# A change to a kernel

A Trainium2 kernel in Tile for eight cores. Each change is traced through the code before it is run; then its result is given, and at the end why.

## The inputs

From the reference program:

~~~python
kernel_name = 'mk_rec_standalone_d1_rec_9885f0'
~~~

The reference program's inputs, by name, type and shape, before any split over the cores:

~~~text
r_inputs: bfloat16 [4096, 201, 64]
L0_rec_att_bn_gamma: bfloat16 [192]
L0_rec_att_bn_beta: bfloat16 [192]
L0_rec_att_bn_mean: bfloat16 [192]
L0_rec_att_bn_var: bfloat16 [192]
L0_rec_att_W1: bfloat16 [192, 128]
L0_rec_att_b1: bfloat16 [128]
L0_rec_att_W2: bfloat16 [128, 64]
L0_rec_att_b2: bfloat16 [64]
L0_rec_att_W3: bfloat16 [64, 1]
L0_rec_att_b3: bfloat16 [1]
L0_rec_din_bn_gamma: bfloat16 [128]
L0_rec_din_bn_beta: bfloat16 [128]
L0_rec_din_bn_mean: bfloat16 [128]
L0_rec_din_bn_var: bfloat16 [128]
L0_rec_din_W1: bfloat16 [128, 200]
L0_rec_din_b1: bfloat16 [200]
L0_rec_din_W2: bfloat16 [200, 80]
L0_rec_din_b2: bfloat16 [80]
L0_rec_f_W: bfloat16 [80, 1]
L0_rec_f_b: bfloat16 [1]
~~~

## The kernel

This version passes the check below.

~~~python
import concourse.tile as tile
from concourse import bass, mybir
from concourse import dve_ops
BF = mybir.dt.bfloat16
F32 = mybir.dt.float32
ALU = mybir.AluOpType
ACTF = mybir.ActivationFunctionType
NB = 512
BLK = 32
NBLK = NB // BLK
SL = 50
IB = 25
NI = NBLK * IB
CH = 4
NCH = NI // CH
EPS = 0.001
SLOPE = 0.0003
def input_shard_spec():
    return {"r_inputs": (("core_a", "core_b", "hbm"), None, None)}
def kernel(tc, ins, outs):
    nc = tc.nc
    x = ins["r_inputs"]
    P = {k[len("L0_rec_"):]: v for k, v in ins.items() if k != "r_inputs"}
    out = outs[0]
    PE = mybir.EngineType.PE
    from contextlib import ExitStack
    with ExitStack() as es:
        es.enter_context(nc.allow_non_contiguous_dma(reason="small parameter vectors"))
        es.enter_context(nc.allow_low_precision(reason="bf16 activations"))
        cst = es.enter_context(tc.sbuf_pool(name="cst", bufs=1))
        xnp = es.enter_context(tc.sbuf_pool(name="xn", bufs=NBLK))
        xtp = es.enter_context(tc.sbuf_pool(name="xt", bufs=6))
        h1p = es.enter_context(tc.sbuf_pool(name="h1", bufs=4))
        h2p = es.enter_context(tc.sbuf_pool(name="h2", bufs=6))
        aip = es.enter_context(tc.sbuf_pool(name="ai", bufs=2))
        map_ = es.enter_context(tc.sbuf_pool(name="ma", bufs=2))
        pl1 = es.enter_context(tc.psum_pool(name="pl1", bufs=2))
        pl2 = es.enter_context(tc.psum_pool(name="pl2", bufs=2))
        pz = es.enter_context(tc.psum_pool(name="pz", bufs=1))
        pw = es.enter_context(tc.psum_pool(name="pw", bufs=1))
        news = cst.tile([128, 4, 64], BF, name="news")
        nc.scalar.dma_start(out=news[:], in_=x[:, 200, :].rearrange("(n p) d -> p n d", p=128))
        w1 = cst.tile([64, 3, 128], BF, name="w1")
        nc.scalar.dma_start(out=w1[:], in_=P["att_W1"].rearrange("(c p) h -> p c h", p=64))
        av = cst.tile([64, 4, 3], BF, name="av")
        for q, n in enumerate(("gamma", "beta", "mean", "var")):
            eng = nc.scalar if q % 2 else nc.gpsimd
            eng.dma_start(out=av[:, q, :], in_=P["att_bn_" + n].rearrange("(c p) -> p c", p=64))
        b1 = cst.tile([128, 1], BF, name="b1")
        nc.gpsimd.dma_start(out=b1[:], in_=P["att_b1"].rearrange("(p o) -> p o", o=1))
        w2 = cst.tile([128, 64], BF, name="w2")
        nc.scalar.dma_start(out=w2[:], in_=P["att_W2"][:, :])
        b2 = cst.tile([128, 1], BF, name="b2")
        w3 = cst.tile([128, 2], BF, name="w3")
        nc.vector.memset(w3[:], 0.0)
        for r in range(2):
            nc.gpsimd.dma_start(out=b2[r * 64:(r + 1) * 64, :], in_=P["att_b2"].rearrange("(p o) -> p o", o=1))
            nc.gpsimd.dma_start(out=w3[r * 64:(r + 1) * 64, r:r + 1], in_=P["att_W3"][:, :])
        b3 = cst.tile([128, 1], BF, name="b3")
        nc.gpsimd.dma_start(out=b3[:], in_=P["att_b3"].rearrange("(o q) -> o q", o=1).to_broadcast([128, 1]))
        xn, xt = [None] * NBLK, [None] * NBLK
        def load(k):
            t = xnp.tile([128, SL * 64], BF, name="xn")
            nc.sync.dma_start(
                out=t[:], in_=x[k * BLK:(k + 1) * BLK, 0:200, :].rearrange("b (j s) d -> b j (s d)", j=4))
            xn[k] = t
        def flip(k):
            t = xtp.tile([128, IB, 128], BF, name="xt")
            nc.sync.dma_start_transpose(out=t[:], in_=xn[k][:])
            xt[k] = t
        load(0)
        load(1)
        ident = cst.tile([128, 128], BF, name="ident")
        nc.gpsimd.memset(ident[:], 1.0)
        nc.gpsimd.affine_select(out=ident[:], in_=ident[:], compare_op=ALU.is_equal, fill=0.0, base=0,
                                pattern=[[-1, 128]], channel_multiplier=1)
        mask = cst.tile([128, BLK], BF, name="mask")
        nc.gpsimd.memset(mask[:], 1.0)
        nc.gpsimd.affine_select(out=mask[:], in_=mask[:], compare_op=ALU.is_ge, fill=0.0, base=0,
                                pattern=[[-4, BLK]], channel_multiplier=1)
        nc.gpsimd.affine_select(out=mask[:], in_=mask[:], compare_op=ALU.is_ge, fill=0.0, base=3,
                                pattern=[[4, BLK]], channel_multiplier=-1)
        i32 = cst.tile([128, 32], F32, name="i32")
        nc.vector.tensor_reduce(out=i32[:], in_=ident[:].rearrange("p (q b) -> p b q", q=4), op=ALU.add,
                                axis=mybir.AxisListType.X)
        ind = cst.tile([128, CH, 32, 4], BF, name="ind")
        for i in range(CH):
            nc.vector.tensor_copy(out=ind[:, i, :, :], in_=i32[:].unsqueeze(2).to_broadcast([128, 32, 4]))
        half = cst.tile([128, 3], F32, name="half")
        nc.gpsimd.memset(half[:], -0.5)
        ve = cst.tile([64, 3], F32, name="ve")
        nc.gpsimd.tensor_scalar(out=ve[:], in0=av[:, 3, :], scalar1=EPS, scalar2=1.0, op0=ALU.add, op1=ALU.mult)
        sc = cst.tile([64, 3], F32, name="sc")
        nc.gpsimd.tensor_tensor(out=sc[:], in0=ve[:], in1=half[0:64, :], op=ALU.pow)
        nc.vector.tensor_mul(out=sc[:], in0=sc[:], in1=av[:, 0, :])
        sh = cst.tile([64, 3], F32, name="sh")
        nc.vector.tensor_mul(out=sh[:], in0=sc[:], in1=av[:, 2, :])
        nc.vector.tensor_sub(out=sh[:], in0=av[:, 1, :], in1=sh[:])
        w1f = cst.tile([64, 3, 128], F32, name="w1f")
        nc.vector.tensor_copy(out=w1f[:], in_=w1[:])
        ws_ = cst.tile([64, 3, 128], F32, name="ws_")
        for c in range(3):
            nc.vector.tensor_scalar(out=ws_[:, c, :], in0=w1f[:, c, :], scalar1=sc[:, c:c + 1], scalar2=None, op0=ALU.mult)
        aw = cst.tile([128, 128], BF, name="aw")
        bw = cst.tile([64, 128], BF, name="bw")
        nc.vector.tensor_sub(out=aw[0:64, :], in0=ws_[:, 0, :], in1=ws_[:, 1, :])
        nc.vector.tensor_add(out=bw[:], in0=ws_[:, 1, :], in1=ws_[:, 2, :])
        nc.gpsimd.dma_start(out=aw[64:128, :], in_=aw[0:64, :])
        b2f = cst.tile([128, 1], F32, name="b2f")
        nc.vector.tensor_copy(out=b2f[:], in_=b2[:])
        b3f = cst.tile([128, 1], F32, name="b3f")
        nc.vector.tensor_copy(out=b3f[:], in_=b3[:])
        newst = cst.tile([64, NB], BF, name="newst")
        pn = pl2.tile([64, NB], BF, name="p2")
        for n in range(4):
            nc.tensor.transpose(pn[:, n * 128:(n + 1) * 128], news[:, n, :], ident[:])
        nc.vector.tensor_copy(out=newst[:], in_=pn[:])
        pc0 = pz.tile([128, 1], F32, name="z")
        for c in range(3):
            nc.tensor.matmul(pc0[:], w1f[:, c, :], sh[:, c:c + 1], start=c == 0, stop=c == 2)
        const = cst.tile([128, 1], F32, name="const")
        nc.vector.tensor_add(out=const[:], in0=pc0[:], in1=b1[:])
        pc = pl2.tile([128, NB], F32, name="p2")
        nc.tensor.matmul(pc[:], bw[:], newst[:], start=True, stop=True)
        cc = cst.tile([128, NB], F32, name="cc")
        nc.vector.tensor_scalar(out=cc[:], in0=pc[:], scalar1=const[:, 0:1], scalar2=None, op0=ALU.add)
        ccx = cst.tile([128, NBLK, BLK, 4], F32, name="ccx")
        for k in range(NBLK):
            (nc.vector if k < 2 else nc.gpsimd).tensor_copy(
                out=ccx[:, k, :, :], in_=cc[:, k * BLK:(k + 1) * BLK].unsqueeze(2).to_broadcast([128, BLK, 4]))
        chl = cst.tile([128, NBLK, 4, BLK], BF, name="chl")
        ccv = cc[:].rearrange("h (k b) -> h k b", b=BLK)
        for r in range(2):
            nc.vector.tensor_copy(out=chl[:, :, 2 * r, :], in_=ccv)
            nc.vector.tensor_sub(out=chl[:, :, 2 * r + 1, :], in0=ccv, in1=chl[:, :, 2 * r, :])
        ce = cst.tile([128, NBLK, 128], BF, name="ce")
        for g in range(2):
            pe_ = pl1.tile([128, 8, 128], BF, name="p1")
            for k in range(8):
                nc.tensor.transpose(pe_[:, k, :], chl[:, g * 8 + k, :, :].rearrange("h a b -> h (a b)"), ident[:])
            nc.vector.tensor_copy(out=ce[:, g * 8:(g + 1) * 8, :], in_=pe_[:])
        flip(0)
        for k in range(2, NBLK):
            load(k)
            flip(k - 1)
        flip(NBLK - 1)
        dv = cst.tile([64, 4, 2], BF, name="dv")
        for q, n in enumerate(("gamma", "beta", "mean", "var")):
            nc.gpsimd.dma_start(out=dv[:, q, :], in_=P["din_bn_" + n].rearrange("(c p) -> p c", p=64))
        d1 = cst.tile([64, 2, 200], BF, name="d1")
        nc.gpsimd.dma_start(out=d1[:], in_=P["din_W1"].rearrange("(c p) h -> p c h", p=64))
        db1 = cst.tile([100, 2], BF, name="db1")
        nc.gpsimd.dma_start(out=db1[:], in_=P["din_b1"].rearrange("(c p) -> p c", p=100))
        d2 = cst.tile([100, 2, 80], BF, name="d2")
        nc.gpsimd.dma_start(out=d2[:], in_=P["din_W2"].rearrange("(c p) h -> p c h", p=100))
        db2 = cst.tile([80, 1], BF, name="db2")
        nc.gpsimd.dma_start(out=db2[:], in_=P["din_b2"].rearrange("(p o) -> p o", o=1))
        fw = cst.tile([80, 1], BF, name="fw")
        nc.gpsimd.dma_start(out=fw[:], in_=P["f_W"][:, :])
        fb = cst.tile([1, 1], BF, name="fb")
        nc.gpsimd.dma_start(out=fb[:], in_=P["f_b"].rearrange("(p o) -> p o", o=1))
        dve_ = cst.tile([64, 2], F32, name="dve_")
        nc.gpsimd.tensor_scalar(out=dve_[:], in0=dv[:, 3, :], scalar1=EPS, scalar2=1.0, op0=ALU.add, op1=ALU.mult)
        dsc = cst.tile([64, 2], F32, name="dsc")
        nc.gpsimd.tensor_tensor(out=dsc[:], in0=dve_[:], in1=half[0:64, 0:2], op=ALU.pow)
        nc.gpsimd.tensor_mul(out=dsc[:], in0=dsc[:], in1=dv[:, 0, :])
        dsh = cst.tile([64, 2], F32, name="dsh")
        nc.gpsimd.tensor_mul(out=dsh[:], in0=dsc[:], in1=dv[:, 2, :])
        nc.gpsimd.tensor_sub(out=dsh[:], in0=dv[:, 1, :], in1=dsh[:])
        d1f = cst.tile([64, 2, 200], F32, name="d1f")
        nc.gpsimd.tensor_copy(out=d1f[:], in_=d1[:])
        du = cst.tile([128, 200], BF, name="du")
        dn = cst.tile([64, 200], BF, name="dn")
        nc.gpsimd.tensor_scalar(out=du[0:64, :], in0=d1[:, 0, :], scalar1=dsc[:, 0:1], scalar2=1.0, op0=ALU.mult, op1=ALU.mult)
        nc.gpsimd.tensor_scalar(out=dn[:], in0=d1[:, 1, :], scalar1=dsc[:, 1:2], scalar2=1.0, op0=ALU.mult, op1=ALU.mult)
        nc.gpsimd.dma_start(out=du[64:128, :], in_=du[0:64, :])
        ust = cst.tile([128, NB], BF, name="ust")
        h1s, h2s = {}, {}
        zt, mas, wst = {}, {}, {}
        def segs(c):
            i = c * CH
            while i < (c + 1) * CH:
                k = i // IB
                e = min((c + 1) * CH, (k + 1) * IB)
                yield k, i - k * IB, e - i, i - c * CH
                i = e
        def l1(c):
            p = pl1.tile([128, 2, CH * 128], F32, name="p1")
            onact = c % 3 == 2
            for k, i0, n, o in segs(c):
                for r in range(2):
                    rs = slice(r * 64, (r + 1) * 64)
                    dst = p[:, r, o * 128:(o + n) * 128]
                    nc.tensor.matmul(dst, aw[rs, :], xt[k][rs, i0:i0 + n, :], start=True, stop=not onact)
                if onact:
                    for r in range(2):
                        rs = slice(r * 64, (r + 1) * 64)
                        dst = p[:, r, o * 128:(o + n) * 128]
                        nc.tensor.matmul(dst, ce[rs, k, :], ind[rs, 0:n, :, :], start=False, stop=True)
            h = h1p.tile([128, 2, CH * 128], BF, name="h1")
            if onact:
                nc.scalar.activation(out=h[:], in_=p[:], func=ACTF.Relu)
            else:
                for k, i0, n, o in segs(c):
                    sl = slice(o * 128, (o + n) * 128)
                    ss = list(segs(c))
                    rr = [slice(0, 2)] if len(ss) == 1 else [slice(0, 1), slice(1, 2)]
                    for r in rr:
                        m = (r.stop - r.start) * n
                        nc.vector.custom_op(
                            dve_ops.TENSOR_ADD_SAT,
                            out=h[:, r, sl].rearrange("p r (i q) -> p (r i) q", q=128),
                            in0=p[:, r, sl].rearrange("p r (i q) -> p (r i) q", q=128),
                            in1=ccx[:, k, :, :].rearrange("h b j -> h (b j)").unsqueeze(1).to_broadcast([128, m, 128]),
                            s0=3.4028234663852886e38, s1=0.0)
            h1s[c] = h
        def l2(c):
            p = pl2.tile([128, CH * 128], F32, name="p2")
            for r in range(2):
                nc.tensor.matmul(p[r * 64:(r + 1) * 64, :], w2[:], h1s[c][:, r, :], start=True, stop=True)
            h = h2p.tile([128, CH * 128], BF, name="h2")
            nc.scalar.activation(out=h[:], in_=p[:], func=ACTF.Relu, bias=b2f[:, 0:1])
            h2s[c] = h
        def l3(gi):
            k, i = divmod(gi, IB)
            c, o = divmod(gi, CH)
            if i == 0:
                zt[k] = pz.tile([128, SL], F32, name="z")
            nc.tensor.matmul(zt[k][:, 2 * i:2 * i + 2], h2s[c][:, o * 128:(o + 1) * 128], w3[:], start=True, stop=True)
            if i == IB - 1:
                a = aip.tile([128, SL], F32, name="ai")
                nc.scalar.activation(out=a[:], in_=zt[k][:], func=ACTF.Sigmoid, bias=b3f[:, 0:1])
                m = map_.tile([128, SL, BLK], BF, name="ma")
                nc.gpsimd.tensor_tensor(out=m[:], in0=mask[:].unsqueeze(1).to_broadcast([128, SL, BLK]),
                                        in1=a[:].unsqueeze(2).to_broadcast([128, SL, BLK]), op=ALU.mult)
                mas[k] = m
        def wsum(k, i):
            if i == 0:
                wst[k] = pw.tile([128, 2, BLK], F32, name="w")
            w = wst[k]
            nc.tensor.matmul(w[:], xn[k][:, i * 128:(i + 1) * 128], mas[k][:, 2 * i:2 * i + 2, :],
                             start=i == 0, stop=i == IB - 1)
            if i == IB - 1:
                for r in range(2):
                    rs = slice(r * 64, (r + 1) * 64)
                    nc.vector.tensor_copy(out=ust[rs, k * BLK:(k + 1) * BLK], in_=w[rs, r, :])
        G = 2
        zp = wp = 0
        ready = {}
        rnd = 0
        with tc.manual_schedule(engines={PE, mybir.EngineType.Activation, mybir.EngineType.DVE}):
            while wp < NI:
                g = rnd * G
                for c in range(g, g + G):
                    if c < NCH:
                        l1(c)
                for c in range(g - G, g):
                    if 0 <= c < NCH:
                        l2(c)
                n = 0
                while zp < NI and zp // CH < g - G and n < 12:
                    l3(zp)
                    zp += 1
                    n += 1
                    if zp % IB == 0:
                        ready[zp // IB - 1] = rnd
                        break
                n = 0
                while wp < NI and ready.get(wp // IB, rnd) + 2 < rnd and n < 12:
                    wsum(*divmod(wp, IB))
                    wp += 1
                    n += 1
                    if wp % IB == 0:
                        break
                rnd += 1
        pb = pz.tile([100, 2], F32, name="z")
        for m in range(2):
            for c in range(2):
                nc.tensor.matmul(pb[:, m:m + 1], d1f[:, c, m * 100:(m + 1) * 100], dsh[:, c:c + 1], start=c == 0, stop=c == 1)
        bd1 = cst.tile([100, 2], F32, name="bd1")
        nc.vector.tensor_add(out=bd1[:], in0=pb[:], in1=db1[:])
        bd2 = cst.tile([80, 1], F32, name="bd2")
        nc.vector.tensor_copy(out=bd2[:], in_=db2[:])
        fbf = cst.tile([1, 1], F32, name="fbf")
        nc.vector.tensor_copy(out=fbf[:], in_=fb[:])
        a1 = cst.tile([100, 2, NB], BF, name="a1")
        t1 = cst.tile([100, 2, NB], F32, name="t1")
        for m in range(2):
            pd = pl2.tile([100, NB], F32, name="p2")
            ms = slice(m * 100, (m + 1) * 100)
            nc.tensor.matmul(pd[:], du[:, ms], ust[:], start=True, stop=False)
            nc.tensor.matmul(pd[:], dn[:, ms], newst[:], start=False, stop=True)
            nc.scalar.activation(out=t1[:, m, :], in_=pd[:], func=ACTF.Identity, bias=bd1[:, m:m + 1])
            nc.vector.scalar_tensor_tensor(out=a1[:, m, :], in0=t1[:, m, :], scalar=SLOPE, in1=t1[:, m, :],
                                           op0=ALU.mult, op1=ALU.max)
        pd2 = pw.tile([80, NB], F32, name="w")
        for m in range(2):
            nc.tensor.matmul(pd2[:], d2[:, m, :], a1[:, m, :], start=m == 0, stop=m == 1)
        t2 = cst.tile([80, NB], F32, name="t2")
        nc.scalar.activation(out=t2[:], in_=pd2[:], func=ACTF.Identity, bias=bd2[:, 0:1])
        a2 = cst.tile([80, NB], BF, name="a2")
        nc.vector.scalar_tensor_tensor(out=a2[:], in0=t2[:], scalar=SLOPE, in1=t2[:], op0=ALU.mult, op1=ALU.max)
        pd3 = pz.tile([1, NB], F32, name="z")
        nc.tensor.matmul(pd3[:], fw[:], a2[:], start=True, stop=True)
        y = cst.tile([1, NB], BF, name="y")
        nc.scalar.activation(out=y[:], in_=pd3[:], func=ACTF.Sigmoid, bias=fbf[:, 0:1])
        every = cst.tile([1, 8, NB], BF, name="every")
        with tc.collective(replica_groups=[list(range(8))], shared_outs=[every[:]], sems=1) as co:
            (recv,) = co.sems
            inc = co.remote_dma_broadcast_einops(every[:], y[:], remote_sem=recv, repeat="R p f -> S p R f")
            co.wait_inc(recv, inc, acquire=[every[:]])
        nc.sync.dma_start(out=out[:, :].rearrange("(p f) o -> p (f o)", p=1), in_=every[:].rearrange("p r f -> p (r f)"))
~~~

## The check

Each version is built for the chip and then run in the instruction-level simulator with its race detector on. The run must end, and the outputs must be finite and agree with the reference within bounds. A version can fail by a data race, a semaphore race, a deadlock, NaN or inf, wrong values, a read of memory that it has not written, or a refusal by the build. The simulator fills memory that was never written with NaN and refuses most reads of bytes that still belong to an earlier tile. Tile gives a tile its slot at its first write; tiles of one tag take their slots in the order in which the code first writes them, while other ready work may be reordered; a deadlock over slots is found when the kernel is built.

## Change 1, to the kernel above

~~~diff
--- before.py
+++ after.py
@@ -1,3 +1,4 @@
+from contextlib import ExitStack
 import concourse.tile as tile
 from concourse import bass, mybir
 from concourse import dve_ops
@@ -5,6 +6,7 @@
 F32 = mybir.dt.float32
 ALU = mybir.AluOpType
 ACTF = mybir.ActivationFunctionType
+ENG = mybir.EngineType
 NB = 512
 BLK = 32
 NBLK = NB // BLK
@@ -13,156 +15,183 @@
 NI = NBLK * IB
 CH = 4
 NCH = NI // CH
+G = 2
 EPS = 0.001
 SLOPE = 0.0003
+XTB = 7
+BIG = 3.4028234663852886e38
 def input_shard_spec():
     return {"r_inputs": (("core_a", "core_b", "hbm"), None, None)}
+def col(v):
+    return v.rearrange("(p o) -> p o", o=1)
 def kernel(tc, ins, outs):
     nc = tc.nc
     x = ins["r_inputs"]
     P = {k[len("L0_rec_"):]: v for k, v in ins.items() if k != "r_inputs"}
     out = outs[0]
-    PE = mybir.EngineType.PE
-    from contextlib import ExitStack
     with ExitStack() as es:
         es.enter_context(nc.allow_non_contiguous_dma(reason="small parameter vectors"))
         es.enter_context(nc.allow_low_precision(reason="bf16 activations"))
         cst = es.enter_context(tc.sbuf_pool(name="cst", bufs=1))
-        xnp = es.enter_context(tc.sbuf_pool(name="xn", bufs=NBLK))
-        xtp = es.enter_context(tc.sbuf_pool(name="xt", bufs=6))
-        h1p = es.enter_context(tc.sbuf_pool(name="h1", bufs=4))
-        h2p = es.enter_context(tc.sbuf_pool(name="h2", bufs=6))
+        xnp = es.enter_context(tc.sbuf_pool(name="xn", bufs=11))
+        xtp = es.enter_context(tc.sbuf_pool(name="xt", bufs=XTB))
+        h1p = es.enter_context(tc.sbuf_pool(name="h1", bufs=5))
+        h2p = es.enter_context(tc.sbuf_pool(name="h2", bufs=4))
         aip = es.enter_context(tc.sbuf_pool(name="ai", bufs=2))
-        map_ = es.enter_context(tc.sbuf_pool(name="ma", bufs=2))
-        pl1 = es.enter_context(tc.psum_pool(name="pl1", bufs=2))
-        pl2 = es.enter_context(tc.psum_pool(name="pl2", bufs=2))
-        pz = es.enter_context(tc.psum_pool(name="pz", bufs=1))
-        pw = es.enter_context(tc.psum_pool(name="pw", bufs=1))
+        map_ = es.enter_context(tc.sbuf_pool(name="ma", bufs=3))
+        psp = es.enter_context(tc.psum_pool(name="psp", bufs=1))
+        p1 = psp.tile([128, 4, 512], F32, name="p1")
+        p2 = psp.tile([128, 2, 512], F32, name="p2")
+        zw = psp.tile([128, 2, 512], F32, name="zw")
+        xn, xt = [None] * NBLK, [None] * NBLK
+        def xsrc(k):
+            return x[k * BLK:(k + 1) * BLK, 0:200, :].rearrange("b (j s) d -> b j (s d)", j=4)
+        xt[0] = xtp.tile([128, IB, 128], BF, name="xt")
+        xn[0] = xnp.tile([128, SL * 64], BF, name="xn")
+        cuts = [0, 8, 16, 25]
+        for a, b in zip(cuts, cuts[1:]):
+            nc.sync.dma_start(out=xn[0][:, a * 128:b * 128], in_=xsrc(0)[:, :, a * 128:b * 128])
+        def load(k):
+            xn[k] = xnp.tile([128, SL * 64], BF, name="xn")
+            nc.sync.dma_start(out=xn[k][:], in_=xsrc(k))
+        def flip(k):
+            xt[k] = xtp.tile([128, IB, 128], BF, name="xt")
+            nc.sync.dma_start_transpose(out=xt[k][:], in_=xn[k][:])
+        vr = cst.tile([4, 192], BF, name="vr")
+        w1 = cst.tile([128, 3, 128], BF, name="w1")
         news = cst.tile([128, 4, 64], BF, name="news")
+        nc.scalar.dma_start(out=vr[3:4, :], in_=P["att_bn_var"].rearrange("(o p) -> o p", o=1))
+        nc.gpsimd.dma_start(out=vr[0:1, :], in_=P["att_bn_gamma"].rearrange("(o p) -> o p", o=1))
+        nc.scalar.dma_start(out=w1[0:64], in_=P["att_W1"].rearrange("(c p) h -> p c h", p=64))
+        nc.gpsimd.dma_start(out=vr[1:2, :], in_=P["att_bn_beta"].rearrange("(o p) -> o p", o=1))
+        nc.scalar.dma_start(out=w1[64:128], in_=P["att_W1"].rearrange("(c p) h -> p c h", p=64))
+        nc.gpsimd.dma_start(out=vr[2:3, :], in_=P["att_bn_mean"].rearrange("(o p) -> o p", o=1))
         nc.scalar.dma_start(out=news[:], in_=x[:, 200, :].rearrange("(n p) d -> p n d", p=128))
-        w1 = cst.tile([64, 3, 128], BF, name="w1")
-        nc.scalar.dma_start(out=w1[:], in_=P["att_W1"].rearrange("(c p) h -> p c h", p=64))
-        av = cst.tile([64, 4, 3], BF, name="av")
-        for q, n in enumerate(("gamma", "beta", "mean", "var")):
-            eng = nc.scalar if q % 2 else nc.gpsimd
-            eng.dma_start(out=av[:, q, :], in_=P["att_bn_" + n].rearrange("(c p) -> p c", p=64))
+        nc.scalar.preload_act_table_set("sigmoid_and_others")
+        load(1)
+        load(2)
         b1 = cst.tile([128, 1], BF, name="b1")
-        nc.gpsimd.dma_start(out=b1[:], in_=P["att_b1"].rearrange("(p o) -> p o", o=1))
+        nc.scalar.dma_start(out=b1[:], in_=col(P["att_b1"]))
         w2 = cst.tile([128, 64], BF, name="w2")
         nc.scalar.dma_start(out=w2[:], in_=P["att_W2"][:, :])
         b2 = cst.tile([128, 1], BF, name="b2")
-        w3 = cst.tile([128, 2], BF, name="w3")
-        nc.vector.memset(w3[:], 0.0)
+        w3 = cst.tile([128, 1], BF, name="w3")
         for r in range(2):
-            nc.gpsimd.dma_start(out=b2[r * 64:(r + 1) * 64, :], in_=P["att_b2"].rearrange("(p o) -> p o", o=1))
-            nc.gpsimd.dma_start(out=w3[r * 64:(r + 1) * 64, r:r + 1], in_=P["att_W3"][:, :])
+            nc.scalar.dma_start(out=b2[r * 64:(r + 1) * 64, :], in_=col(P["att_b2"]))
+            nc.scalar.dma_start(out=w3[r * 64:(r + 1) * 64, :], in_=P["att_W3"][:, :])
         b3 = cst.tile([128, 1], BF, name="b3")
-        nc.gpsimd.dma_start(out=b3[:], in_=P["att_b3"].rearrange("(o q) -> o q", o=1).to_broadcast([128, 1]))
-        xn, xt = [None] * NBLK, [None] * NBLK
-        def load(k):
-            t = xnp.tile([128, SL * 64], BF, name="xn")
-            nc.sync.dma_start(
-                out=t[:], in_=x[k * BLK:(k + 1) * BLK, 0:200, :].rearrange("b (j s) d -> b j (s d)", j=4))
-            xn[k] = t
-        def flip(k):
-            t = xtp.tile([128, IB, 128], BF, name="xt")
-            nc.sync.dma_start_transpose(out=t[:], in_=xn[k][:])
-            xt[k] = t
-        load(0)
-        load(1)
+        nc.scalar.dma_start(out=b3[:], in_=P["att_b3"].rearrange("(o q) -> o q", o=1).to_broadcast([128, 1]))
+        flip(1)
+        for k in range(3, XTB):
+            load(k)
+            flip(k - 1)
         ident = cst.tile([128, 128], BF, name="ident")
-        nc.gpsimd.memset(ident[:], 1.0)
+        nc.vector.memset(ident[:], 1.0)
         nc.gpsimd.affine_select(out=ident[:], in_=ident[:], compare_op=ALU.is_equal, fill=0.0, base=0,
                                 pattern=[[-1, 128]], channel_multiplier=1)
-        mask = cst.tile([128, BLK], BF, name="mask")
-        nc.gpsimd.memset(mask[:], 1.0)
-        nc.gpsimd.affine_select(out=mask[:], in_=mask[:], compare_op=ALU.is_ge, fill=0.0, base=0,
-                                pattern=[[-4, BLK]], channel_multiplier=1)
-        nc.gpsimd.affine_select(out=mask[:], in_=mask[:], compare_op=ALU.is_ge, fill=0.0, base=3,
-                                pattern=[[4, BLK]], channel_multiplier=-1)
+        half = cst.tile([128, 3], F32, name="half")
+        nc.vector.memset(half[:], -0.5)
+        mask = cst.tile([128, 16], BF, name="mask")
+        nc.vector.memset(mask[:], 1.0)
+        for q, (a, b) in enumerate(zip(cuts, cuts[1:])):
+            for (c0, c1, bank, eng) in ((a, min(b, a + 8), q, q % 2), (a + 8, b, 3, 1)):
+                if c1 <= c0:
+                    continue
+                pt = p1[:, bank, :].bitcast(BF).rearrange("p (i q) -> p i q", q=128)
+                for i in range(c0, c1):
+                    nc.tensor.transpose(pt[:, i - c0, :], xn[0][:, i * 128:(i + 1) * 128], ident[:])
+                if eng:
+                    nc.scalar.copy(out=xt[0][:, c0:c1, :], in_=pt[:, 0:c1 - c0, :])
+                else:
+                    nc.vector.tensor_copy(out=xt[0][:, c0:c1, :], in_=pt[:, 0:c1 - c0, :])
+        pv = zw[:, 0, 0:64].bitcast(BF)
+        for c in range(3):
+            for r in range(2):
+                nc.tensor.transpose(pv[r * 64:(r + 1) * 64, 4 * c:4 * c + 4], vr[:, c * 64:(c + 1) * 64],
+                                    ident[0:4, 0:4])
+        av = cst.tile([128, 3, 4], F32, name="av")
+        nc.vector.tensor_copy(out=av[:], in_=pv[:, 0:12].rearrange("p (c q) -> p c q", q=4))
+        ve = cst.tile([128, 3], F32, name="ve")
+        nc.vector.tensor_scalar(out=ve[:], in0=av[:, :, 3], scalar1=EPS, scalar2=None, op0=ALU.add)
+        sc = cst.tile([128, 3], F32, name="sc")
+        nc.gpsimd.tensor_tensor(out=sc[:], in0=ve[:], in1=half[:], op=ALU.pow)
+        nc.vector.tensor_mul(out=sc[:], in0=sc[:], in1=av[:, :, 0])
+        tb = cst.tile([128, 128], F32, name="tb")
+        nc.vector.tensor_scalar(out=tb[:], in0=w1[:, 1, :], scalar1=sc[:, 1:2], scalar2=None, op0=ALU.mult)
+        aw = cst.tile([128, 128], BF, name="aw")
+        nc.vector.scalar_tensor_tensor(out=aw[:], in0=w1[:, 0, :], scalar=sc[:, 0:1], in1=tb[:], op0=ALU.mult, op1=ALU.subtract)
+        bw = cst.tile([64, 128], BF, name="bw")
+        nc.vector.scalar_tensor_tensor(out=bw[:], in0=w1[0:64, 2, :], scalar=sc[0:64, 2:3], in1=tb[0:64, :], op0=ALU.mult, op1=ALU.add)
+        sh = cst.tile([128, 3], F32, name="sh")
+        nc.vector.tensor_mul(out=sh[:], in0=sc[:], in1=av[:, :, 2])
+        nc.vector.tensor_sub(out=sh[:], in0=av[:, :, 1], in1=sh[:])
+        w1f = cst.tile([64, 3, 128], F32, name="w1f")
+        nc.gpsimd.tensor_copy(out=w1f[:], in_=w1[0:64])
+        newst = cst.tile([64, NB], BF, name="newst")
+        pn = p2[0:64, 0, 0:256].bitcast(BF)
+        for n in range(4):
+            nc.tensor.transpose(pn[:, n * 128:(n + 1) * 128], news[:, n, :], ident[:])
+        nc.vector.tensor_copy(out=newst[:], in_=pn)
+        pc0 = zw[:, 1, 0:1]
+        for c in range(3):
+            nc.tensor.matmul(pc0, w1f[:, c, :], sh[0:64, c:c + 1], start=c == 0, stop=c == 2)
+        const = cst.tile([128, 1], F32, name="const")
+        nc.vector.tensor_add(out=const[:], in0=pc0, in1=b1[:])
+        pc = p2[:, 1, :]
+        nc.tensor.matmul(pc, bw[:], newst[:], start=True, stop=True)
+        ccx = cst.tile([128, NBLK, BLK, 4], F32, name="ccx")
+        pcv = pc.rearrange("h (k b) -> h k b", b=BLK)
+        nc.vector.tensor_scalar(out=ccx[:, 0], in0=pcv[:, 0, :].unsqueeze(2).to_broadcast([128, BLK, 4]),
+                                scalar1=const[:, 0:1], scalar2=None, op0=ALU.add)
+        nc.scalar.activation(out=ccx[:, 1:].rearrange("h k b j -> h (k b) j"),
+                             in_=pc[:, BLK:].unsqueeze(2).to_broadcast([128, NB - BLK, 4]),
+                             func=ACTF.Identity, bias=const[:, 0:1])
+        chl = cst.tile([128, NBLK, 4, BLK], BF, name="chl")
+        ce = cst.tile([128, NBLK, 128], BF, name="ce")
+        for q, (a, b) in enumerate(((0, 1), (1, 8), (8, 16))):
+            v = nc.vector if q == 0 else nc.gpsimd
+            for r in range(2):
+                v.tensor_copy(out=chl[:, a:b, 2 * r, :], in_=ccx[:, a:b, :, 0])
+                v.tensor_sub(out=chl[:, a:b, 2 * r + 1, :], in0=ccx[:, a:b, :, 0], in1=chl[:, a:b, 2 * r, :])
+            pe_ = zw[:, q % 2, :].bitcast(BF).rearrange("p (k h) -> p k h", h=128)
+            for k in range(a, b):
+                nc.tensor.transpose(pe_[:, k - a, :], chl[:, k].rearrange("h a b -> h (a b)"), ident[:])
+            (nc.vector.tensor_copy if q == 0 else nc.scalar.copy)(out=ce[:, a:b, :], in_=pe_[:, 0:b - a, :])
         i32 = cst.tile([128, 32], F32, name="i32")
         nc.vector.tensor_reduce(out=i32[:], in_=ident[:].rearrange("p (q b) -> p b q", q=4), op=ALU.add,
                                 axis=mybir.AxisListType.X)
         ind = cst.tile([128, CH, 32, 4], BF, name="ind")
         for i in range(CH):
-            nc.vector.tensor_copy(out=ind[:, i, :, :], in_=i32[:].unsqueeze(2).to_broadcast([128, 32, 4]))
-        half = cst.tile([128, 3], F32, name="half")
-        nc.gpsimd.memset(half[:], -0.5)
-        ve = cst.tile([64, 3], F32, name="ve")
-        nc.gpsimd.tensor_scalar(out=ve[:], in0=av[:, 3, :], scalar1=EPS, scalar2=1.0, op0=ALU.add, op1=ALU.mult)
-        sc = cst.tile([64, 3], F32, name="sc")
-        nc.gpsimd.tensor_tensor(out=sc[:], in0=ve[:], in1=half[0:64, :], op=ALU.pow)
-        nc.vector.tensor_mul(out=sc[:], in0=sc[:], in1=av[:, 0, :])
-        sh = cst.tile([64, 3], F32, name="sh")
-        nc.vector.tensor_mul(out=sh[:], in0=sc[:], in1=av[:, 2, :])
-        nc.vector.tensor_sub(out=sh[:], in0=av[:, 1, :], in1=sh[:])
-        w1f = cst.tile([64, 3, 128], F32, name="w1f")
-        nc.vector.tensor_copy(out=w1f[:], in_=w1[:])
-        ws_ = cst.tile([64, 3, 128], F32, name="ws_")
-        for c in range(3):
-            nc.vector.tensor_scalar(out=ws_[:, c, :], in0=w1f[:, c, :], scalar1=sc[:, c:c + 1], scalar2=None, op0=ALU.mult)
-        aw = cst.tile([128, 128], BF, name="aw")
-        bw = cst.tile([64, 128], BF, name="bw")
-        nc.vector.tensor_sub(out=aw[0:64, :], in0=ws_[:, 0, :], in1=ws_[:, 1, :])
-        nc.vector.tensor_add(out=bw[:], in0=ws_[:, 1, :], in1=ws_[:, 2, :])
-        nc.gpsimd.dma_start(out=aw[64:128, :], in_=aw[0:64, :])
+            nc.gpsimd.tensor_copy(out=ind[:, i, :, :], in_=i32[:].unsqueeze(2).to_broadcast([128, 32, 4]))
+        for r in range(2):
+            m = mask[r * 64:(r + 1) * 64, :]
+            nc.gpsimd.affine_select(out=m, in_=m, compare_op=ALU.is_ge, fill=0.0, base=0,
+                                    pattern=[[-4, 16]], channel_multiplier=1)
+            nc.gpsimd.affine_select(out=m, in_=m, compare_op=ALU.is_ge, fill=0.0, base=3,
+                                    pattern=[[4, 16]], channel_multiplier=-1)
         b2f = cst.tile([128, 1], F32, name="b2f")
-        nc.vector.tensor_copy(out=b2f[:], in_=b2[:])
+        nc.gpsimd.tensor_copy(out=b2f[:], in_=b2[:])
         b3f = cst.tile([128, 1], F32, name="b3f")
-        nc.vector.tensor_copy(out=b3f[:], in_=b3[:])
-        newst = cst.tile([64, NB], BF, name="newst")
-        pn = pl2.tile([64, NB], BF, name="p2")
-        for n in range(4):
-            nc.tensor.transpose(pn[:, n * 128:(n + 1) * 128], news[:, n, :], ident[:])
-        nc.vector.tensor_copy(out=newst[:], in_=pn[:])
-        pc0 = pz.tile([128, 1], F32, name="z")
-        for c in range(3):
-            nc.tensor.matmul(pc0[:], w1f[:, c, :], sh[:, c:c + 1], start=c == 0, stop=c == 2)
-        const = cst.tile([128, 1], F32, name="const")
-        nc.vector.tensor_add(out=const[:], in0=pc0[:], in1=b1[:])
-        pc = pl2.tile([128, NB], F32, name="p2")
-        nc.tensor.matmul(pc[:], bw[:], newst[:], start=True, stop=True)
-        cc = cst.tile([128, NB], F32, name="cc")
-        nc.vector.tensor_scalar(out=cc[:], in0=pc[:], scalar1=const[:, 0:1], scalar2=None, op0=ALU.add)
-        ccx = cst.tile([128, NBLK, BLK, 4], F32, name="ccx")
-        for k in range(NBLK):
-            (nc.vector if k < 2 else nc.gpsimd).tensor_copy(
-                out=ccx[:, k, :, :], in_=cc[:, k * BLK:(k + 1) * BLK].unsqueeze(2).to_broadcast([128, BLK, 4]))
-        chl = cst.tile([128, NBLK, 4, BLK], BF, name="chl")
-        ccv = cc[:].rearrange("h (k b) -> h k b", b=BLK)
-        for r in range(2):
-            nc.vector.tensor_copy(out=chl[:, :, 2 * r, :], in_=ccv)
-            nc.vector.tensor_sub(out=chl[:, :, 2 * r + 1, :], in0=ccv, in1=chl[:, :, 2 * r, :])
-        ce = cst.tile([128, NBLK, 128], BF, name="ce")
-        for g in range(2):
-            pe_ = pl1.tile([128, 8, 128], BF, name="p1")
-            for k in range(8):
-                nc.tensor.transpose(pe_[:, k, :], chl[:, g * 8 + k, :, :].rearrange("h a b -> h (a b)"), ident[:])
-            nc.vector.tensor_copy(out=ce[:, g * 8:(g + 1) * 8, :], in_=pe_[:])
-        flip(0)
-        for k in range(2, NBLK):
-            load(k)
-            flip(k - 1)
-        flip(NBLK - 1)
+        nc.gpsimd.tensor_copy(out=b3f[:], in_=b3[:])
         dv = cst.tile([64, 4, 2], BF, name="dv")
         for q, n in enumerate(("gamma", "beta", "mean", "var")):
             nc.gpsimd.dma_start(out=dv[:, q, :], in_=P["din_bn_" + n].rearrange("(c p) -> p c", p=64))
         d1 = cst.tile([64, 2, 200], BF, name="d1")
         nc.gpsimd.dma_start(out=d1[:], in_=P["din_W1"].rearrange("(c p) h -> p c h", p=64))
-        db1 = cst.tile([100, 2], BF, name="db1")
-        nc.gpsimd.dma_start(out=db1[:], in_=P["din_b1"].rearrange("(c p) -> p c", p=100))
+        db1 = cst.tile([1, 200], BF, name="db1")
+        nc.gpsimd.dma_start(out=db1[:], in_=P["din_b1"].rearrange("(o p) -> o p", o=1))
         d2 = cst.tile([100, 2, 80], BF, name="d2")
         nc.gpsimd.dma_start(out=d2[:], in_=P["din_W2"].rearrange("(c p) h -> p c h", p=100))
-        db2 = cst.tile([80, 1], BF, name="db2")
-        nc.gpsimd.dma_start(out=db2[:], in_=P["din_b2"].rearrange("(p o) -> p o", o=1))
+        db2 = cst.tile([1, 80], BF, name="db2")
+        nc.gpsimd.dma_start(out=db2[:], in_=P["din_b2"].rearrange("(o p) -> o p", o=1))
         fw = cst.tile([80, 1], BF, name="fw")
         nc.gpsimd.dma_start(out=fw[:], in_=P["f_W"][:, :])
         fb = cst.tile([1, 1], BF, name="fb")
-        nc.gpsimd.dma_start(out=fb[:], in_=P["f_b"].rearrange("(p o) -> p o", o=1))
-        dve_ = cst.tile([64, 2], F32, name="dve_")
-        nc.gpsimd.tensor_scalar(out=dve_[:], in0=dv[:, 3, :], scalar1=EPS, scalar2=1.0, op0=ALU.add, op1=ALU.mult)
+        nc.gpsimd.dma_start(out=fb[:], in_=col(P["f_b"]))
+        dvv = cst.tile([64, 2], F32, name="dvv")
+        nc.gpsimd.tensor_scalar(out=dvv[:], in0=dv[:, 3, :], scalar1=EPS, scalar2=1.0, op0=ALU.add, op1=ALU.mult)
         dsc = cst.tile([64, 2], F32, name="dsc")
-        nc.gpsimd.tensor_tensor(out=dsc[:], in0=dve_[:], in1=half[0:64, 0:2], op=ALU.pow)
+        nc.gpsimd.tensor_tensor(out=dsc[:], in0=dvv[:], in1=half[0:64, 0:2], op=ALU.pow)
         nc.gpsimd.tensor_mul(out=dsc[:], in0=dsc[:], in1=dv[:, 0, :])
         dsh = cst.tile([64, 2], F32, name="dsh")
         nc.gpsimd.tensor_mul(out=dsh[:], in0=dsc[:], in1=dv[:, 2, :])
@@ -174,9 +203,13 @@
         nc.gpsimd.tensor_scalar(out=du[0:64, :], in0=d1[:, 0, :], scalar1=dsc[:, 0:1], scalar2=1.0, op0=ALU.mult, op1=ALU.mult)
         nc.gpsimd.tensor_scalar(out=dn[:], in0=d1[:, 1, :], scalar1=dsc[:, 1:2], scalar2=1.0, op0=ALU.mult, op1=ALU.mult)
         nc.gpsimd.dma_start(out=du[64:128, :], in_=du[0:64, :])
+        ones = cst.tile([1, NB], BF, name="ones")
+        nc.gpsimd.memset(ones[:], 1.0)
+        fbf = cst.tile([1, 1], F32, name="fbf")
+        nc.gpsimd.tensor_copy(out=fbf[:], in_=fb[:])
+        bd1 = cst.tile([1, 200], BF, name="bd1")
         ust = cst.tile([128, NB], BF, name="ust")
-        h1s, h2s = {}, {}
-        zt, mas, wst = {}, {}, {}
+        h1s, h2s, mas = {}, {}, {}
         def segs(c):
             i = c * CH
             while i < (c + 1) * CH:
@@ -185,125 +218,145 @@
                 yield k, i - k * IB, e - i, i - c * CH
                 i = e
         def l1(c):
-            p = pl1.tile([128, 2, CH * 128], F32, name="p1")
-            onact = c % 3 == 2
-            for k, i0, n, o in segs(c):
+            ss = list(segs(c))
+            act = {0: 1, 1: 0, 2: None}[c % 3]
+            pb = [p1[:, (c % 2) * 2 + r, :] for r in range(2)]
+            for k, i0, n, o in ss:
                 for r in range(2):
                     rs = slice(r * 64, (r + 1) * 64)
-                    dst = p[:, r, o * 128:(o + n) * 128]
-                    nc.tensor.matmul(dst, aw[rs, :], xt[k][rs, i0:i0 + n, :], start=True, stop=not onact)
-                if onact:
-                    for r in range(2):
-                        rs = slice(r * 64, (r + 1) * 64)
-                        dst = p[:, r, o * 128:(o + n) * 128]
-                        nc.tensor.matmul(dst, ce[rs, k, :], ind[rs, 0:n, :, :], start=False, stop=True)
+                    nc.tensor.matmul(pb[r][:, o * 128:(o + n) * 128], aw[rs, :], xt[k][rs, i0:i0 + n, :],
+                                     start=True, stop=act != r)
+                if act is not None:
+                    rs = slice(act * 64, (act + 1) * 64)
+                    nc.tensor.matmul(pb[act][:, o * 128:(o + n) * 128], ce[rs, k, :], ind[rs, 0:n, :, :],
+                                     start=False, stop=True)
             h = h1p.tile([128, 2, CH * 128], BF, name="h1")
-            if onact:
-                nc.scalar.activation(out=h[:], in_=p[:], func=ACTF.Relu)
-            else:
-                for k, i0, n, o in segs(c):
-                    sl = slice(o * 128, (o + n) * 128)
-                    ss = list(segs(c))
-                    rr = [slice(0, 2)] if len(ss) == 1 else [slice(0, 1), slice(1, 2)]
-                    for r in rr:
-                        m = (r.stop - r.start) * n
-                        nc.vector.custom_op(
-                            dve_ops.TENSOR_ADD_SAT,
-                            out=h[:, r, sl].rearrange("p r (i q) -> p (r i) q", q=128),
-                            in0=p[:, r, sl].rearrange("p r (i q) -> p (r i) q", q=128),
-                            in1=ccx[:, k, :, :].rearrange("h b j -> h (b j)").unsqueeze(1).to_broadcast([128, m, 128]),
-                            s0=3.4028234663852886e38, s1=0.0)
             h1s[c] = h
-        def l2(c):
-            p = pl2.tile([128, CH * 128], F32, name="p2")
-            for r in range(2):
-                nc.tensor.matmul(p[r * 64:(r + 1) * 64, :], w2[:], h1s[c][:, r, :], start=True, stop=True)
-            h = h2p.tile([128, CH * 128], BF, name="h2")
-            nc.scalar.activation(out=h[:], in_=p[:], func=ACTF.Relu, bias=b2f[:, 0:1])
-            h2s[c] = h
+            def addrelu(o_ap, i_ap, k, n):
+                nc.vector.custom_op(
+                    dve_ops.TENSOR_ADD_SAT,
+                    out=o_ap.rearrange("p (i q) -> p i q", q=128), in0=i_ap.rearrange("p (i q) -> p i q", q=128),
+                    in1=ccx[:, k].rearrange("h b j -> h (b j)").unsqueeze(1).to_broadcast([128, n, 128]),
+                    s0=BIG, s1=0.0)
+            if act is None and len(ss) == 1:
+                b0 = (c % 2) * 2
+                addrelu(h[:].rearrange("p r f -> p (r f)"), p1[:, b0:b0 + 2, :].rearrange("p r f -> p (r f)"),
+                        ss[0][0], 2 * CH)
+                return
+            for r in range(2):
+                if act == r:
+                    nc.scalar.activation(out=h[:, r, :], in_=pb[r], func=ACTF.Relu)
+                else:
+                    for k, i0, n, o in ss:
+                        sl = slice(o * 128, (o + n) * 128)
+                        addrelu(h[:, r, sl], pb[r][:, sl], k, n)
+        def l2(cs):
+            for q, c in enumerate(cs):
+                for r in range(2):
+                    nc.tensor.matmul(p2[r * 64:(r + 1) * 64, q, :], w2[:], h1s[c][:, r, :], start=True, stop=True)
+            h = h2p.tile([128, G, CH * 128], BF, name="h2")
+            nc.scalar.activation(out=h[:, 0:len(cs), :], in_=p2[:, 0:len(cs), :], func=ACTF.Relu, bias=b2f[:, 0:1])
+            for q, c in enumerate(cs):
+                h2s[c] = h[:, q, :]
         def l3(gi):
             k, i = divmod(gi, IB)
             c, o = divmod(gi, CH)
-            if i == 0:
-                zt[k] = pz.tile([128, SL], F32, name="z")
-            nc.tensor.matmul(zt[k][:, 2 * i:2 * i + 2], h2s[c][:, o * 128:(o + 1) * 128], w3[:], start=True, stop=True)
+            for r in range(2):
+                rs = slice(r * 64, (r + 1) * 64)
+                nc.tensor.matmul(zw[:, r, i:i + 1], h2s[c][rs, o * 128:(o + 1) * 128], w3[rs, :],
+                                 start=i == 0, stop=True, skip_group_check=True)
             if i == IB - 1:
-                a = aip.tile([128, SL], F32, name="ai")
-                nc.scalar.activation(out=a[:], in_=zt[k][:], func=ACTF.Sigmoid, bias=b3f[:, 0:1])
-                m = map_.tile([128, SL, BLK], BF, name="ma")
-                nc.gpsimd.tensor_tensor(out=m[:], in0=mask[:].unsqueeze(1).to_broadcast([128, SL, BLK]),
-                                        in1=a[:].unsqueeze(2).to_broadcast([128, SL, BLK]), op=ALU.mult)
+                a = aip.tile([128, IB, 2], F32, name="ai")
+                nc.scalar.activation(out=a[:].rearrange("p i r -> p r i"), in_=zw[:, :, 0:IB], func=ACTF.Sigmoid,
+                                     bias=b3f[:, 0:1])
+                m = map_.tile([128, SL, 16], BF, name="ma")
+                v = nc.vector if k == NBLK - 1 else nc.gpsimd
+                v.tensor_tensor(out=m[:], in0=mask[:].unsqueeze(1).to_broadcast([128, SL, 16]),
+                                in1=a[:].rearrange("p i r -> p (i r)").unsqueeze(2).to_broadcast([128, SL, 16]),
+                                op=ALU.mult)
                 mas[k] = m
         def wsum(k, i):
-            if i == 0:
-                wst[k] = pw.tile([128, 2, BLK], F32, name="w")
-            w = wst[k]
-            nc.tensor.matmul(w[:], xn[k][:, i * 128:(i + 1) * 128], mas[k][:, 2 * i:2 * i + 2, :],
-                             start=i == 0, stop=i == IB - 1)
+            for r in range(2):
+                rs = slice(r * 64, (r + 1) * 64)
+                nc.tensor.matmul(zw[:, r, 64:96], xn[k][rs, i * 128:(i + 1) * 128],
+                                 mas[k][rs, 2 * i:2 * i + 2, :],
+                                 start=i == 0 and k == NBLK - 1, stop=i == IB - 1, skip_group_check=True)
             if i == IB - 1:
                 for r in range(2):
                     rs = slice(r * 64, (r + 1) * 64)
-                    nc.vector.tensor_copy(out=ust[rs, k * BLK:(k + 1) * BLK], in_=w[rs, r, :])
-        G = 2
+                    nc.vector.tensor_copy(
+                        out=ust[rs, k * BLK:(k + 1) * BLK].rearrange("d (r b) -> d r b", r=2),
+                        in_=zw[rs, :, 64 + 16 * r:80 + 16 * r])
+        a1 = cst.tile([100, 2, NB], BF, name="a1")
+        t1 = cst.tile([100, 2, NB], F32, name="t1")
+        a2 = cst.tile([80, NB], BF, name="a2")
+        y = cst.tile([1, NB], BF, name="y")
+        def din_bias():
+            for c in range(2):
+                nc.tensor.matmul(p1[0:1, 3, 0:200], dsh[:, c:c + 1], d1f[:, c, :], start=c == 0, stop=c == 1)
+            nc.vector.tensor_add(out=bd1[:], in0=p1[0:1, 3, 0:200], in1=db1[:])
+        def din(lo, hi):
+            s, n = slice(lo, hi), hi - lo
+            for m in range(2):
+                ms = slice(m * 100, (m + 1) * 100)
+                pd = p1[0:100, m, 0:n]
+                nc.tensor.matmul(pd, bd1[:, ms], ones[:, s], start=True, stop=False)
+                nc.tensor.matmul(pd, dn[:, ms], newst[:, s], start=False, stop=False)
+                nc.tensor.matmul(pd, du[:, ms], ust[:, s], start=False, stop=True)
+            pd = p1[0:100, 0:2, 0:n]
+            nc.vector.tensor_scalar(out=t1[:, :, s], in0=pd, scalar1=SLOPE, scalar2=None, op0=ALU.mult)
+            nc.vector.tensor_tensor(out=a1[:, :, s], in0=pd, in1=t1[:, :, s], op=ALU.max)
+            pd = p1[0:80, 2, 0:n]
+            nc.tensor.matmul(pd, db2[:], ones[:, s], start=True, stop=False)
+            for m in range(2):
+                nc.tensor.matmul(pd, d2[:, m, :], a1[:, m, s], start=False, stop=m == 1)
+            nc.vector.tensor_scalar(out=t1[0:80, 0, s], in0=pd, scalar1=SLOPE, scalar2=None, op0=ALU.mult)
+            nc.vector.tensor_tensor(out=a2[:, s], in0=pd, in1=t1[0:80, 0, s], op=ALU.max)
+            nc.tensor.matmul(p1[0:1, 3, 0:n], fw[:], a2[:, s], start=True, stop=True)
+            nc.scalar.activation(out=y[:, s], in_=p1[0:1, 3, 0:n], func=ACTF.Sigmoid, bias=fbf[:, 0:1])
         zp = wp = 0
         ready = {}
         rnd = 0
-        with tc.manual_schedule(engines={PE, mybir.EngineType.Activation, mybir.EngineType.DVE}):
+        biased = False
+        flipped = XTB - 1
+        with tc.manual_schedule(engines={ENG.PE, ENG.Activation, ENG.DVE}):
             while wp < NI:
                 g = rnd * G
-                for c in range(g, g + G):
-                    if c < NCH:
-                        l1(c)
-                for c in range(g - G, g):
-                    if 0 <= c < NCH:
-                        l2(c)
+                while flipped < min(NBLK, (g * CH) // IB + XTB):
+                    if flipped + 1 < NBLK:
+                        load(flipped + 1)
+                    flip(flipped)
+                    flipped += 1
+                for c in range(g, min(g + G, NCH)):
+                    l1(c)
+                cs = [c for c in range(g - G, g) if 0 <= c < NCH]
+                if cs:
+                    l2(cs)
+                if g >= NCH and not biased:
+                    din_bias()
+                    biased = True
+                n = 0
+                while wp < NI and ready.get(wp // IB, rnd) + 1 < rnd and n < 12:
+                    wsum(*divmod(wp, IB))
+                    wp += 1
+                    n += 1
+                    if wp % IB == 0:
+                        if wp == NI - IB:
+                            assert biased
+                            din(0, NB - BLK)
+                        break
                 n = 0
                 while zp < NI and zp // CH < g - G and n < 12:
+                    if zp % IB == 0 and wp < (zp // IB - 1) * IB:
+                        break
                     l3(zp)
                     zp += 1
                     n += 1
                     if zp % IB == 0:
                         ready[zp // IB - 1] = rnd
                         break
-                n = 0
-                while wp < NI and ready.get(wp // IB, rnd) + 2 < rnd and n < 12:
-                    wsum(*divmod(wp, IB))
-                    wp += 1
-                    n += 1
-                    if wp % IB == 0:
-                        break
                 rnd += 1
-        pb = pz.tile([100, 2], F32, name="z")
-        for m in range(2):
-            for c in range(2):
-                nc.tensor.matmul(pb[:, m:m + 1], d1f[:, c, m * 100:(m + 1) * 100], dsh[:, c:c + 1], start=c == 0, stop=c == 1)
-        bd1 = cst.tile([100, 2], F32, name="bd1")
-        nc.vector.tensor_add(out=bd1[:], in0=pb[:], in1=db1[:])
-        bd2 = cst.tile([80, 1], F32, name="bd2")
-        nc.vector.tensor_copy(out=bd2[:], in_=db2[:])
-        fbf = cst.tile([1, 1], F32, name="fbf")
-        nc.vector.tensor_copy(out=fbf[:], in_=fb[:])
-        a1 = cst.tile([100, 2, NB], BF, name="a1")
-        t1 = cst.tile([100, 2, NB], F32, name="t1")
-        for m in range(2):
-            pd = pl2.tile([100, NB], F32, name="p2")
-            ms = slice(m * 100, (m + 1) * 100)
-            nc.tensor.matmul(pd[:], du[:, ms], ust[:], start=True, stop=False)
-            nc.tensor.matmul(pd[:], dn[:, ms], newst[:], start=False, stop=True)
-            nc.scalar.activation(out=t1[:, m, :], in_=pd[:], func=ACTF.Identity, bias=bd1[:, m:m + 1])
-            nc.vector.scalar_tensor_tensor(out=a1[:, m, :], in0=t1[:, m, :], scalar=SLOPE, in1=t1[:, m, :],
-                                           op0=ALU.mult, op1=ALU.max)
-        pd2 = pw.tile([80, NB], F32, name="w")
-        for m in range(2):
-            nc.tensor.matmul(pd2[:], d2[:, m, :], a1[:, m, :], start=m == 0, stop=m == 1)
-        t2 = cst.tile([80, NB], F32, name="t2")
-        nc.scalar.activation(out=t2[:], in_=pd2[:], func=ACTF.Identity, bias=bd2[:, 0:1])
-        a2 = cst.tile([80, NB], BF, name="a2")
-        nc.vector.scalar_tensor_tensor(out=a2[:], in0=t2[:], scalar=SLOPE, in1=t2[:], op0=ALU.mult, op1=ALU.max)
-        pd3 = pz.tile([1, NB], F32, name="z")
-        nc.tensor.matmul(pd3[:], fw[:], a2[:], start=True, stop=True)
-        y = cst.tile([1, NB], BF, name="y")
-        nc.scalar.activation(out=y[:], in_=pd3[:], func=ACTF.Sigmoid, bias=fbf[:, 0:1])
+            din(NB - BLK, NB)
         every = cst.tile([1, 8, NB], BF, name="every")
         with tc.collective(replica_groups=[list(range(8))], shared_outs=[every[:]], sems=1) as co:
             (recv,) = co.sems
~~~

### Trace

1. Hunks in order.
 - Header: `XTB = 7`, `BIG`, `G`, `col`.
 - Pools: `xn` 16 to 11, `xt` 7, `h1` 5, `h2` 4 (now `G` chunks each), `ma` 3. Four PSUM pools become `p1` (4 banks), `p2` (2) and `zw` (2), each one lasting tile.
 - Setup: `xn[0]` arrives in three DMAs, and `xt[0]` is made by PE transposes. Batch-norm vectors go through `vr`, the weights are folded on VectorE, and `ccx` is written straight from PSUM. `mask` is 16 wide, `w3` is one column.
 - Loop: `l1` splits banks per half. `l3` and `wsum` share `zw` with few starts. `din` runs in `p1`, with biases as K=1 matmuls. Loads and flips move inside the loop.

2. Space. PSUM is 4+2+2 = 8 banks, exactly the eight that exist. In SBUF, `xn` plus `xt` go from 22 tiles of 6400 bytes to 18, while the new small tiles add a few KiB. The large pools shrink, so the total falls.

3. Is `xt[0]` complete? `cuts = [0, 8, 16, 25]`. q=0 puts 0..7 in bank 0, q=1 puts 8..15 in bank 1, q=2 puts 16..23 in bank 2, and `(a + 8, b, 3, 1)` puts 24 in bank 3. A bank bitcast to bf16 holds 1024 elements, or 8 transposes. All 25 are covered, with even aligned runs, as the Trainium skill's PSUM page requires of 2-byte transposes.

4. Parameters. `vr` rows 0..3 are gamma, beta, mean and var, all four loaded. Transposing [4,64] six times fills `pv` columns 0..11 on both halves, and `av` reads exactly `pv[:, 0:12]`. `aw` = w0·s0 − w1·s1 and `bw` = w2·s2 + w1·s1, which match the old sums. GpSimd's `pow` reads only SBUF. `w1` is loaded on both halves, so the old copy to `aw[64:128]` is not missed.

5. `ccx` and `ce`. `pc` is [128,512]. VectorE writes block 0, and ScalarE writes blocks 1..15 from `pc[:, BLK:]` (480×4 = 15×128 elements). `chl` reads `ccx[..., 0]`, the same value as the old `cc`. `pe_` uses `zw` banks 0, 1, 0, with 1, 7 and 8 transposes of 256 bytes, at most 2048. Each is an access to the same bank of the same tile as the earlier read and is therefore ordered by Tile after it.

6. `mask` is selected on each 64-partition slice, with base 0 and then base 3. The intended value is 1 where (p mod 64)//4 equals the column. That holds if the channel counts from the slice's start. The Trainium skill does not say how this instruction counts channels for a slice, so this remains a residual risk.

7. `l1` banks: chunk c uses `(c % 2) * 2 + r`. Row half r writes only bank r of its pair, and the correction uses `ce[rs...]` with rs equal to that same half. No two row tiles meet in one bank. For a chunk crossing blocks, the first segment's `start=False` matmul precedes the second segment's start, so clearing the bank's bits breaks no open sum. The joined `addrelu` has 2·4 = 8 groups of 128, equal to the 1024 columns of two adjacent banks.

8. The main question: `wsum` has `start=i == 0 and k == NBLK - 1`, so blocks 0..14 start on whatever bits stand in columns 64..95. The Trainium skill's PSUM page says a start clears the bits of the whole bank over the written quadrants, and leaves the data. `l3` starts with M=128 in banks 0 and 1, so `l3(k+1, 0)` clears everything. The requirement: `l3` of block k+1 must begin after `wsum(k-1)` ends and before `wsum(k)` begins.

9. Run by hand. `l3` may advance to zp < 8(rnd−1), at most 12 a round, breaking at a block end.
 - rnd 2, 3, 4: zp 8, 16, 24. rnd 5: zp 25, `ready[0]=5`. rnd 6: 5+1<6 is false, so no wsum; zp 37, block 1 has started.
 - rnd 7: wp 12, zp 48. rnd 8: wp 24, zp 50, `ready[1]=8`. rnd 9: wp 25 and break; then the guard `wp < (2-1)*25` is false, and `l3(2,0)` starts; zp 62.
 - rnd 10: wsum(1) begins. The bits were cleared in rnd 9.
 - rnd 11: wp 49, zp 75. rnd 12: wp 50, zp 87. rnd 13: wsum(2).

10. Middle: `ready` 3, 4, 5, 6, 7 fall at rounds 14, 17, 20, 23, 26. wp ends its blocks at 15, 18, 21, 24, 27, and each next `l3` starts in that same round, after the wsum. Then rnd 28 gives wp 187, zp 216; rnd 29 wp 199, zp 224; rnd 30 wp 200, zp 225, `ready[8]=30`. rnd 31: the wsum test 31<31 is false, and block 9's `l3` starts with wp 200 not below 200. rnd 34 starts block 10 with wp 225, which is rnd 9 shifted by 25 rounds and 200 steps. So the pattern repeats and the interval holds every time.

11. Last trips: `ready[14]=48`, `l3(15,0)` in 49, wsum(14) in 50..52. zp reaches 400 in 51. wsum(15) starts in 53 with its own start, when no logit columns remain open. wp = 375 in rnd 52 calls `din(0, 480)`. `din_bias` ran at rnd 50 (g = 100), so the assert holds. `ust` columns 0..479 are then written.

12. Within `l3`, columns 1..24 have no start; their bits were cleared at i=0 and each column is written once, so they are overwritten. A wsum in between touches only columns 64..95. ScalarE's and VectorE's reads of `zw` are ordered with PE by Tile's same-bank tracking.

13. Half layout: `zw[:, r, 64:96]` sums over batches 16r..16r+15, with columns (s parity, b). The copy takes rows `rs` and columns 64+16r, giving [64, 2, 16] into `(r b)`. That is 32 batches in order.

14. Slots. `xt[0]` is first written after flips 1..5, then flip(6): seven tiles in seven slots. flip(7) comes at rnd 4, after block 0's `l1`; even if it had to wait for block 1, `l1` of block 1 needs no flip(7). load(11) at rnd 13 needs an `xn` slot, and wsum(0) ended at rnd 9; load(15) at rnd 25 needs wsum(4), which ended at rnd 21. `h2`: a round-R write needs zp ≥ 8(R−4), and the lag never passes 8 beyond that limit. `h1` has at most 4 live of 5. `ma` has at most 2 live. No cycle appears.

15. `din`: each VectorE instruction has one PSUM input, since `t1` is SBUF. Banks 0, 1, 2, 3 are reused after `l1(99)` in rnd 49. K=1, 64, 80, 100 and 128 all start at row 0, so no distinct row tiles within `din`. `bd1` in bf16 adds a small rounding before a sigmoid. `ones`, `db2` and `fbf` are written before the loop.

16. Weighing. The riskiest access is the unstarted `wsum` accumulation on shared banks; it is closed by `if zp % IB == 0 and wp < (zp // IB - 1) * IB: break` together with `ready... + 1 < rnd`, as counted. What is left is the sliced `affine_select` and a few builder names that cannot be settled from the lines. The forecast is a pass.

Verdict before the run: it passes the check (chance of passing: 77 in 100).

### Result

The version passed the check.

## Why change 1 passed

A near version deadlocked:

~~~text
concourse.bass_interp.DeadlockException: Deadlock detected!
Tile xt_172 (needed by I-173, InstDmaTransposeAnt from kernel.py::57) is waiting for a slot of tag 'xt' (without tag= or offset=, a tile's tag is its name) of pool 'xt' (bufs=5); all of that tag's slots are held by xt_152, xt_156, xt_160, xt_164, xt_168.
If the tiles on a line above must be live at the same time, raise bufs= for their tag or give some of them another tag.
Core 0, ins I-177, InstDmaTransposeAnt from kernel.py::57 deadlocked waiting for instruction I-173, InstDmaTransposeAnt from kernel.py::57 to start in instruction I-177
[cut]
~~~

From that version to this one (the hunks that bear on the fault; 6 others are left out):

~~~diff
--- before.py
+++ after.py
@@ -19,4 +19,5 @@
 EPS = 0.001
 SLOPE = 0.0003
+XTB = 7
 BIG = 3.4028234663852886e38
 def input_shard_spec():
@@ -33,6 +34,6 @@
         es.enter_context(nc.allow_low_precision(reason="bf16 activations"))
         cst = es.enter_context(tc.sbuf_pool(name="cst", bufs=1))
-        xnp = es.enter_context(tc.sbuf_pool(name="xn", bufs=NBLK))
-        xtp = es.enter_context(tc.sbuf_pool(name="xt", bufs=5))
+        xnp = es.enter_context(tc.sbuf_pool(name="xn", bufs=11))
+        xtp = es.enter_context(tc.sbuf_pool(name="xt", bufs=XTB))
         h1p = es.enter_context(tc.sbuf_pool(name="h1", bufs=5))
         h2p = es.enter_context(tc.sbuf_pool(name="h2", bufs=4))
@@ -81,8 +83,7 @@
         nc.scalar.dma_start(out=b3[:], in_=P["att_b3"].rearrange("(o q) -> o q", o=1).to_broadcast([128, 1]))
         flip(1)
-        for k in range(3, NBLK):
+        for k in range(3, XTB):
             load(k)
             flip(k - 1)
-        flip(NBLK - 1)
         ident = cst.tile([128, 128], BF, name="ident")
         nc.vector.memset(ident[:], 1.0)
@@ -314,7 +319,13 @@
         rnd = 0
         biased = False
+        flipped = XTB - 1
         with tc.manual_schedule(engines={ENG.PE, ENG.Activation, ENG.DVE}):
             while wp < NI:
                 g = rnd * G
+                while flipped < min(NBLK, (g * CH) // IB + XTB):
+                    if flipped + 1 < NBLK:
+                        load(flipped + 1)
+                    flip(flipped)
+                    flipped += 1
                 for c in range(g, min(g + G, NCH)):
                     l1(c)
~~~

The likeliest break is the order of the `xt` tiles. The deciding rule, stated with the check, is that a tile takes its slot at its first write and tiles of one tag are first written in code order.

Before block 0's PE transposes the code issues `flip(1)` and, from `for k in range(3, XTB)`, flips 2 to 5. `xt[0]` is written sixth. `flipped = XTB - 1` then sends `flip(6)` at round 0, filling the seven slots. `flip(7)` waits until `(g * CH) // IB` is 1, at round 4, after `l1(6)` in round 3 has made block 0's last read.

The near version sent flips 1 to 15 into `bufs=5` before the writes to `xt[0]`. Its message shows five `xt` tiles holding every slot while `xt_172`, written by a transposing DMA, waits. By the order of first writes these are flips 1 to 5, with flip 6 waiting. A slot frees only when `l1` has read block 1, but `l1` reads block 0 first, and `xt[0]` stands in line behind flips 6 to 15. That closes the cycle.

The other risk, `wsum` without a start for blocks 0 to 14, holds through the guard `wp < (zp // IB - 1) * IB` and `ready.get(wp // IB, rnd) + 1 < rnd`. `l3`'s start clears both banks' bits between consecutive blocks' sums.

On a chip. No chip run of this version is shown, and a pass in the simulator leaves that open.

The trace in hindsight. The forecast was right. Steps 8 to 11 settle the bits in `zw`, and step 14 settles the slots; the recounted rounds agree, among them `ready[8]=30`, `ready[14]=48`, load(11) in round 13 and load(15) in round 25.

Step 2 is false in "The large pools shrink": `xt` grows from 6 to 7 tiles, and `h1` and `h2` by 2048 bytes each. `xn` and `ma` do shrink, and the total still falls, since `xn` alone gives up 32000 bytes.

Step 6 left open how the sliced `affine_select` counts channels. The pass settles it for the simulator: a count from partition 0 would have zeroed the upper half of `mask`.

To carry over. When tile loads are moved ahead of a loop, count the first writes of each tag in code order up to the first reader that frees a slot, and check that the tile this reader needs is not queued behind a write that must wait for that slot.
